# A change to a kernel

A Trainium2 kernel in raw Bass. Each change is traced through the code before it is run; then its result is given, and at the end why.

## The inputs

From the reference program:

~~~python
kernel_name = 'mk_xattn_ffn_d1_seqx_r4_4fec20'
~~~

The reference program's inputs, by name, type and shape:

~~~text
x: float32 [2, 1024, 256]
ctx_1024: float32 [2, 64, 256]
mask_BxS2_bk0: bool [2, 64]
L0_xattn_ln_x_w: float32 [256]
L0_xattn_ln_x_b: float32 [256]
L0_xattn_ln_l_w: float32 [256]
L0_xattn_ln_l_b: float32 [256]
L0_xattn_Wq: float32 [256, 512]
L0_xattn_Wkv: float32 [256, 1024]
L0_xattn_q_scale: float32 [64]
L0_xattn_k_scale: float32 [64]
L0_xattn_Wo: float32 [512, 256]
L0_xattn_ln_o_w: float32 [256]
L0_xattn_ln_o_b: float32 [256]
L0_ffn_router_w: float32 [256, 16]
L0_ffn_expert_bias: float32 [16]
L0_ffn_shared_w1: float32 [1, 256, 1024]
L0_ffn_shared_w2: float32 [1, 256, 1024]
L0_ffn_shared_w3: float32 [1, 1024, 256]
L0_ffn_routed_w1: float32 [16, 256, 256]
L0_ffn_routed_w2: float32 [16, 256, 256]
L0_ffn_routed_w3: float32 [16, 256, 256]
~~~

## The kernel

This version passes the check below. Parts that the changes do not touch are left out, as marked.

~~~python
from contextlib import ExitStack
import concourse.bass as bass
from concourse import mybir
F32 = mybir.dt.float32
F32R = mybir.dt.float32r
I32 = mybir.dt.int32
ACT = mybir.ActivationFunctionType
ALU = mybir.AluOpType
AX = mybir.AxisListType
B, S, D = 2, 1024, 256
M = 64
H, DH = 8, 64
INNER = H * DH
P = 128
DK = D // P
TQ = S // P
TK = TQ + 1
NT = B * TQ
BH = B * H
QC = 512
CH = S // QC
SCALE = 8.0
LN_EPS, L2_EPS = 1e-5, 1e-12
MASKED = -1e30
E, HID = 16, 256
SH = 1024
SU = SH // P
GR = 512
RCOL = 32
RT = P // RCOL
RR = TQ // RT
NG = NT * P // GR
TOP = 2
NS = (TOP * NT * P + E * (P - 1)) // P
NGAT = 3
FAR = 99.0
PAIRS = B * H // 2
NCH = PAIRS * CH
BATCH = 3
PHASES = TK // BATCH
RING = 3
# ... lines 42 to 48 stand in the diff
    eng.wait_ge(sem, value)
def build(nc, x, ctx, mask, ln_x_w, ln_x_b, ln_l_w, ln_l_b, wq, wkv, q_scale, k_scale, wo,
          ln_o_w, ln_o_b, router_w, expert_bias, sw1, sw2, sw3, rw1, rw2, rw3, out, dbg=None):
    es = ExitStack()
    def sb(name, shape, dt=F32, stack=es):
        return stack.enter_context(nc.sbuf_tensor(name, shape, dt))
    def sem(name):
# ... lines 56 to 61 stand in the diff
    zero = sb("zero", [P, 1])
    zrow = sb("zrow", [P, D])
    lnw = sb("lnw", [P, 2, 2, DK])
    qks = sb("qks", [P, 2])
    maskf = sb("maskf", [P, B])
    mask_i = sb("mask_i", [M, B], I32)
    maskrow_i = sb("maskrow_i", [P, B, M], I32)
    wr = sb("wr", [P, DK, RCOL])
    ebias = sb("ebias", [P, E])
    exps = sb("exps", [P, NS + 1], I32)
    posi = sb("posi", [P, NT, TOP], I32)
    gate = sb("gate", [P, NT, TOP])
    st = sb("st", [P, 2, 6])
    mv = sb("mv", [P, 2, 2])
    sd = sb("sd", [P, 2, 1])
    rs = sb("rs", [P, 2, 1])
    first = ExitStack()
    wqkv = sb("wqkv", [P, DK, 3 * INNER], stack=first)
    xin = sb("xin", [P, 2, D], stack=first)
    xn = sb("xn", [P, 2, D], stack=first)
    xn2 = sb("xn2", [P, 2, D], stack=first)
    xT = sb("xT", [P, 2, DK, P], stack=first)
    sq = sb("sq", [P, 2, INNER], stack=first)
    ssq = sb("ssq", [P, 2 * H], stack=first)
    nrm = sb("nrm", [P, 2 * H], stack=first)
    rnr = sb("rnr", [P, 2 * H], stack=first)
    first_end = nc.sbuf_bytes_remaining
    first.close()
# ... lines 90 to 95 left out
    gat = [sb(f"slot_result{i}", [P, TOP, D], stack=moe) for i in range(NGAT)]
    moe.close()
    early = ExitStack()
    prob = sb("prob", [P, PROBS, 2, QC], stack=early)
    early.enter_context(nc.sbuf_tensor("rest_of_first", [P, (nc.sbuf_bytes_remaining - first_end) // 4], F32))
    att = ExitStack()
    on = sb("on", [P, TQ, B, INNER], stack=att)
    kn = sb("kn", [P, TK, B, INNER], stack=att)
    vn = sb("vn", [P, TK, B, INNER], stack=att)
    k_hi, k_lo, q_hi, q_lo = [], [], [], []
    for i in range(2):
        k_hi.append(sb(f"k_hi{i}", [P, TK * P], F32R, att))
        k_lo.append(sb(f"k_lo{i}", [P, TK * P], F32R, att))
        q_hi.append(sb(f"q_hi{i}", [P, S], F32R, att))
        q_lo.append(sb(f"q_lo{i}", [P, S], F32R, att))
# ... lines 111 to 122 stand in the diff
    att_end = nc.sbuf_bytes_remaining
    att.close()
    ffn = ExitStack()
    w3r = sb("w3r", [P, E, HID // P, D], stack=ffn)
    x2 = sb("x2", [P, NT, D], stack=ffn)
    xf = sb("xf", [P, NT, D], stack=ffn)
    xfT = sb("xfT", [P, DK, NT * P], stack=ffn)
    w12r = sb("w12r", [P, E, DK, 2 * HID], stack=ffn)
# ... lines 131 to 137 stand in the diff
    W12_AT = 4 * (B * H * TQ * DH + 3 * NT * D)
    CST_AT = 4 * (TQ + 2 * TK) * B * INNER
    rt.enter_context(nc.sbuf_tensor("below_consts", [P, CST_AT // 4], F32))
    below_bytes = nc.sbuf_bytes_remaining
    wo_sb = sb("wo_sb", [P, INNER // P, D], stack=rt)
    lno = sb("lno", [P, 2, D], stack=rt)
    xres = sb("xres", [P, 2, 2, D], stack=rt)
    yn = sb("yn", [P, 2, D], stack=rt)
    cst_bytes = below_bytes - nc.sbuf_bytes_remaining
    onehot = [sb(f"onehot{k}", [P, NT, E], stack=rt) for k in range(TOP)]
    logits = sb("logits", [P, RR, B * P], stack=rt)
    score = sb("score", [P, NT, E], stack=rt)
    sel = sb("sel", [P, NT, E], stack=rt)
    work = [sb(f"work{k}", [P, NT, E], stack=rt) for k in range(2)]
    best = sb("best", [P, NT], stack=rt)
# ... lines 153 to 166 left out
    rt_bytes = below_bytes - nc.sbuf_bytes_remaining
    PER_E = 4 * DK * 2 * HID
    OVER_C = (CST_AT - W12_AT) // PER_E
    OVER_R = (CST_AT + cst_bytes - W12_AT) // PER_E
    OVER_END = -(-(CST_AT + rt_bytes - W12_AT) // PER_E)
    rt.close()
    early.close()
    bank = [es.enter_context(nc.psum_tensor(f"bank{i}", [P, 512], F32)) for i in range(8)]
    ident_made, ln_loaded, w_loaded = sem("ident_made"), sem("ln_weights_loaded"), sem("projections_loaded")
    consts_loaded, consts_made, masks_made = sem("consts_loaded"), sem("consts_made"), sem("masks_made")
    xs_zeroed = sem("xs_zeroed")
    x_loaded, x_used, var_ready, rs_ready = sem("x_loaded"), sem("x_used"), sem("var_ready"), sem("rs_ready")
    xnorm_ready, xt_turned, xT_ready = sem("xnorm_ready"), sem("xt_turned"), sem("xT_ready")
    q_made, k_made, v_made = sem("q_made"), sem("k_made"), sem("v_made")
    sq_ready, ssq_ready, nrm_ready = sem("sq_ready"), sem("ssq_ready"), sem("nrm_ready")
    q_used, k_used, v_used = sem("q_used"), sem("k_used"), sem("v_used")
    ring_made, ring_used, hi_ready = sem("ring_made"), sem("ring_used"), sem("hi_ready")
# ... lines 184 to 189 stand in the diff
    xf_ready, xf_turned, xf_moved = sem("xf_ready"), sem("xf_turned"), sem("xf_moved")
    logits_made, logits_ready, logits_turned = sem("logits_made"), sem("logits_ready"), sem("logits_turned")
    d_consts, score_ready, taken_ready, counts_made, routed = (sem("d_consts"), sem("score_ready"),
                                                              sem("taken_ready"), sem("counts_made"), sem("routed"))
    placed, gates_ready, scattered = sem("placed"), sem("gates_ready"), sem("scattered")
    w12s_loaded, w3s_loaded, wr_loaded = sem("w12s_loaded"), sem("w3s_loaded"), sem("routed_weights_loaded")
    hid_made, sil_ready, hid_ready, ysh_made, ysh_added = (sem("hid_made"), sem("sil_ready"), sem("hid_ready"),
                                                         sem("ysh_made"), sem("ysh_added"))
    slot_loaded = [sem(f"slot_loaded{i}") for i in range(4)]
    slot_turned, slotT_ready, w_placed, rh_made = (sem("slot_turned"), sem("slotT_ready"), sem("w_placed"),
                                                   sem("rh_made"))
    rsil_ready, rg_ready, ry_made, yo_ready = sem("rsil_ready"), sem("rg_ready"), sem("ry_made"), sem("yo_ready")
    yo_stored = [sem(f"yo_stored{i}") for i in range(2)]
    gathered = [sem(f"gathered{i}") for i in range(NGAT)]
    combined, out_stored = sem("combined"), sem("out_stored")
# ... lines 205 to 222 left out
    TURN_AT = {0: (0, 1), 1: (2, 3, 4)}
    K_LEFT, K_RIGHT, Q_LEFT, Q_RIGHT, K_CTX = range(TURNS)
    ring_at, ring_order = {}, []
    def ring_put(*key):
        ring_at[key] = len(ring_order)
        ring_order.append(key)
    def ring_rounds(i, numbers):
        for r in numbers:
            if r is not None:
                ring_put("piece", i, r, 0)
                ring_put("piece", i, r, 1)
    for g in range(TURNS):
        ring_put("turn", 0, g)
    ring_rounds(0, range(NROUND))
    for i in range(PAIRS):
        ring_put("neg", i)
        for f in range(CH * PHASES):
            if i + 1 < PAIRS:
                for g in TURN_AT.get(f, ()):
                    ring_put("turn", i + 1, g)
                ring_rounds(i + 1, ROUNDS.get(f, ()))
            if f == PHASES:
                ring_put("sum", 2 * i)
# ... lines 246 to 251 stand in the diff
    LOW, HIGH = slice(0, DH), slice(DH, P)
    GB = NG - 1
    FIRST = 2
    EARLY = FIRST
    COUNT_AT = 15
    def beside(n):
        t = FIRST + n // 2
        return t if n >= 0 and n % 2 == 0 and t < TQ else None
    def cbanks(t, late=False):
        i = 4 if t == 0 else 2 if t == EARLY and not late else 6
        return bank[i], bank[i + 1]
    block = es.enter_context(nc.Block())
    @block.sync
    def _(sp):
        c = consts_loaded
        def load_x(t, kind):
            wait(sp, x_used, t)
            for b in range(B):
                if kind == "latent":
# ... lines 271 to 277 left out
            sp.dma_start(wqkv[:, k, INNER:], wkv[k * P:(k + 1) * P, :]).then_inc(w_loaded, 16)
        for r in range(2):
            sp.dma_start(qks[r * DH:(r + 1) * DH, 0:1], q_scale.rearrange("(p a) -> p a", a=1)).then_inc(c, 16)
            sp.dma_start(qks[r * DH:(r + 1) * DH, 1:2], k_scale.rearrange("(p a) -> p a", a=1)).then_inc(c, 16)
        for b in range(B):
            sp.dma_start(mask_i[:, b:b + 1], mask[b, :].rearrange("(m a) -> m a", a=1)).then_inc(c, 16)
        for r in (0, DH):
            sp.dma_start(maskrow_i[r:r + 1, :, :], mask.rearrange("(a b) m -> a b m", a=1)).then_inc(c, 16)
        sp.dma_start(ebias[:, :], expert_bias.rearrange("(a d) -> a d", a=1).to_broadcast([P, E])).then_inc(c, 16)
        sp.dma_start(wr[:, :, 0:E], router_w.rearrange("(k p) e -> p k e", p=P)).then_inc(c, 16)
        with sp.Fori(1, TQ) as t:
            load_x(t, "latent")
        load_x(TQ, "context")
        sp.wait_ge(masks_made, 1)
        for s in range(NS):
# ... lines 293 to 298 stand in the diff
        sp.dma_start(lno[:, 1, :], ln_o_b.rearrange("(a d) -> a d", a=1).to_broadcast([P, D])).then_inc(c_loaded, 16)
        def load_res(t):
            wait(sp, xres_used, t - 1)
            for b in range(B):
# ... lines 303 to 308 stand in the diff
            load_res(t)
        def load_w12(e):
            sp.dma_start(w12r[:, e, :, 0:HID], rw1[e].rearrange("(k p) h -> p k h", p=P)).then_inc(wr_loaded, 16)
            sp.dma_start(w12r[:, e, :, HID:], rw2[e].rearrange("(k p) h -> p k h", p=P)).then_inc(wr_loaded, 16)
        with sp.Fori(0, OVER_C) as e:
            load_w12(e)
        with sp.Fori(OVER_END, E) as e:
            load_w12(e)
        sp.wait_ge(y_made, TQ)
        with sp.Fori(0, E) as e:
            sp.dma_start(w3r[:, e, :, :], rw3[e].rearrange("(k p) d -> p k d", p=P)).then_inc(wr_loaded, 16)
        sp.wait_ge(xf_ready, TQ)
        for e in range(OVER_C, OVER_R):
            load_w12(e)
        sp.wait_ge(gates_ready, 1)
# ... lines 324 to 326 left out
        def slot(s, i, c):
            if inside(s + 3):
                wait(sp, slot_turned, s)
# ... lines 330 to 345 left out
    def _(pool):
        g = nc.gpsimd
        g.memset(half[:, :, :], -0.5)
        g.memset(eps[:, :, :], LN_EPS)
        g.memset(ident[:, :], 0.0)
        g.memset(wr[:, :, E:], 0.0)
        g.drain()
        g.affine_select(out=ident[:, :], in_=ident[:, :], compare_op=ALU.not_equal, fill=1.0,
                        base=0, pattern=[[-1, P]], channel_multiplier=1)
        g.drain().then_inc(ident_made, 1)
        def deviations(made, count, ready):
            pool.wait_ge(made, count)
            g.tensor_tensor(sd[:, :, :], mv[:, :, 1:2], eps[:, :, :], ALU.add)
            g.drain()
            g.tensor_tensor(rs[:, :, :], sd[:, :, :], half[:, :, :], ALU.pow).then_inc(ready, 1)
# ... lines 361 to 367 stand in the diff
        g.memset(maskrow[:, :, :].bitcast(F32), 0.0)
        g.drain()
        def stage_a(t):
            deviations(var_ready, 2 * t + 3, rs_ready)
            if not (isinstance(t, int) and t == TQ - 1):
                deviations(var_ready, 2 * t + 4, rs_ready)
        stage_a(0)
        pool.wait_ge(consts_loaded, 16 * NC_CONST)
        g.tensor_scalar(maskf[0:M, :], mask_i[:, :], -1.0, -MASKED, ALU.add, ALU.mult)
        for r in (0, DH):
            g.drain()
            g.tensor_scalar(maskrow[r:r + 1, :, :], maskrow_i[r:r + 1, :, :], -1.0, -MASKED, ALU.add, ALU.mult)
            g.drain()
            g.memset(firstrow[r:r + 1, :].bitcast(F32), 1.0)
            g.drain()
        g.tensor_scalar(qks[:, 0:1], qks[:, 0:1], SCALE, None, ALU.mult)
        for r in (0, DH):
            g.affine_select(out=own_tile[:, :], in_=own_tile[:, :], compare_op=ALU.not_equal, fill=1.0,
                            base=-r, pattern=[[-1, TQ]], channel_multiplier=1)
            g.drain()
        g.drain().then_inc(masks_made, 1)
        with pool.Fori(1, TQ - 1) as t:
            stage_a(t)
# ... lines 391 to 397 stand in the diff
            for kt in range(2, ADDS):
                pool.wait_ge(probs_ready, 2 * (n + kt + 1))
                pool.wait_ge(summed, ADDS * m + kt - 1)
                g.tensor_tensor(acc[:, m % 2, :, :], acc[:, m % 2, :, :], prob[:, (n + kt) % PROBS, :, :],
                                ALU.add).then_inc(summed, 1)
            pool.wait_ge(tail_ready, m + 1)
            pool.wait_ge(summed, ADDS * (m + 1) - 1)
            g.tensor_tensor(acc[:, m % 2, :, :], acc[:, m % 2, :, :], tail[:, :, :], ALU.add).then_inc(summed, 1)
        pool.wait_ge(o_ready, NCH)
        g.memset(upper[:, :], 1.0)
        g.memset(allones[:, :], 1.0)
        g.iota(number_i[:, :], pattern=[[1, E]], base=-int(FAR), channel_multiplier=0)
        g.iota(slot_i[:, :], pattern=[[1, NS + 1]], base=0, channel_multiplier=0)
        g.drain()
        g.tensor_copy(number[:, :], number_i[:, :])
# ... lines 413 to 417 left out
        def add_bias(t):
            pool.wait_ge(xres_loaded[t % 2], 32 * (t // 2 + 1))
            g.tensor_tensor(xres[:, t % 2, :, :], xres[:, t % 2, :, :], lno[:, 1, :].unsqueeze(1).to_broadcast([P, 2, D]),
                            ALU.add).then_inc(xres_ready, 1)
# ... lines 422 to 436 left out
        for n in range(NT):
            wait(pool, combined, n - NGAT + 1)
# ... lines 439 to 443 left out
    def _(pe):
        mm_ = nc.tensor.matmul
        pe.wait_ge(ident_made, 1)
        def turn_x(t):
            pe.wait_ge(xnorm_ready, t + 1)
            for c in range(B):
                for k in range(DK):
                    last = nc.tensor.transpose(bank[c][:, k * P:(k + 1) * P], xn2[:, c, k * P:(k + 1) * P], ident[:, :])
                last.then_inc(xt_turned, 1)
        def project(n, c, j):
            made, used = ((q_made, q_used), (k_made, k_used), (v_made, v_used))[j]
            pe.wait_ge(xT_ready, n + 1)
            wait(pe, used, n - 1)
            for k in range(DK):
                last = mm_(bank[2 + 3 * c + j][:, :], xT[:, c, k, :], wqkv[:, k, j * INNER:(j + 1) * INNER],
# ... lines 459 to 461 left out
        def stage_a(t):
            for j in range(3):
                project(2 * t, 0, j)
            for j in range(2):
                project(2 * t + 1, 1, j)
            turn_x(t + 1)
            project(2 * t + 1, 1, 2)
        pe.wait_ge(w_loaded, 16 * 2 * DK)
        pair_loop(pe, stage_a, TQ)
        for c in range(B):
            for j in (1, 2):
                project(NT + c, c, j)
        pe.wait_ge(q_used, NT)
        pe.wait_ge(k_used, NT + B)
        pe.wait_ge(v_used, NT + B)
# ... lines 477 to 483 stand in the diff
            cols = slice(j * P, (j + 1) * P)
            src, first, n = {K_LEFT: (kn, 0, 4), K_RIGHT: (kn, 4, 4), K_CTX: (kn, TQ, 1),
                             Q_LEFT: (on, 0, 4), Q_RIGHT: (on, 4, 4)}[g]
            dst = ring_slot("turn", i, g)
            for a in range(n):
                last = nc.tensor.transpose(dst[:, a * P:(a + 1) * P], src[:, first + a, b, cols], ident[:, :])
            last.then_inc(ring_made, 1)
        def piece_round(i, r):
            p, b = i % 2, i // (PAIRS // B)
            two = [ring_slot("piece", i, r, h) for h in range(2)]
# ... lines 494 to 507 stand in the diff
                        start=True, stop=False, skip_group_check=True)
                for t in range(TQ):
                    for h, rows in enumerate((LOW, HIGH)):
                        last = mm_(two[h][:, t * M:(t + 1) * M], q_hi[p][rows, t * P:(t + 1) * P],
                                   k_hi[p][rows, S:S + M], start=False, stop=(t == TQ - 1), skip_group_check=True)
                        if t == TQ - 1:
                            last.then_inc(ring_made, 1)
        def turn_neg(i):
            dst = ring_slot("neg", i)
            pe.wait_ge(neg_ready, i + 1)
            nc.tensor.transpose(dst[:, 0:P], zneg[:, :, :].rearrange("p a d -> p (a d)"), ident[:, :])\
                .then_inc(ring_made, 1)
        def score_slot(i, s):
            p = i % 2
            c, kt = divmod(s, TK)
            n = SLOTS * i + s
            keys, queries = slice(kt * P, (kt + 1) * P), slice(c * QC, (c + 1) * QC)
# ... lines 525 to 531 stand in the diff
                        stop=False)
# ... lines 533 to 539 stand in the diff
        def weigh(n):
            m, kt = divmod(n, TK)
            i = m // CH
# ... lines 543 to 549 stand in the diff
            last.then_inc(pv_done, 1)
        def total(m):
# ... lines 552 to 558 stand in the diff
        for r in range(NROUND):
            piece_round(0, r)
        def stage_b(i):
            more = i + 1 < PAIRS
            turn_neg(i)
            for f in range(CH * PHASES):
                rounds = ROUNDS.get(f, (None,) * 4) if more else (None,) * 4
                if more:
                    for g in TURN_AT.get(f, ()):
                        turn_heads(i + 1, g)
                if rounds[0] is not None:
                    piece_round(i + 1, rounds[0])
                for a in range(BATCH):
                    score_slot(i, BATCH * f + a)
                    if rounds[a + 1] is not None:
                        piece_round(i + 1, rounds[a + 1])
                for a in range(BATCH):
                    n = SLOTS * i + BATCH * (f - 1) + a
                    if n >= 0:
                        weigh(n)
                if f == PHASES:
# ... lines 580 to 582 left out
        for i in range(PAIRS):
            stage_b(i)
        for a in range(BATCH):
            weigh(SLOTS * PAIRS - BATCH + a)
        total(NCH - 1)
        pe.wait_ge(o_ready, NCH)
        pe.wait_ge(c_loaded, 48)
        def project_o(t):
# ... lines 591 to 594 left out
            for c in range(B):
                for j in range(4):
                    last = mm_(cbanks(t)[0][:, c * D:(c + 1) * D], on[:, t, c, j * P:(j + 1) * P], wo_sb[:, j, :],
# ... lines 598 to 608 left out
        def route(r):
            pe.wait_ge(xf_moved, RT * (r + 1))
            pe.wait_ge(y_used, RT * (r + 1))
            for k in range(DK):
                for i in range(RT):
                    t = RT * r + i
                    last = mm_(bank[6][i * RCOL:(i + 1) * RCOL, 0:B * P], wr[:, k, :],
                               xfT[:, k, 2 * t * P:(2 * t + 2) * P], start=(k == 0), stop=(k == DK - 1))
            last.then_inc(logits_made, 1)
        def turn_logits():
            pe.wait_ge(logits_ready, RR)
            for r in range(RR):
                for c in range(B):
                    j = B * r + c
                    last = nc.tensor.transpose(bank[6][:, j * P:(j + 1) * P], logits[:, r, c * P:(c + 1) * P],
# ... lines 624 to 629 left out
        def count_tokens():
# ... lines 631 to 633 left out
            mm_(bank[6][:, 0:E], upper[:, :], taken[:, :], start=True, stop=True)
            mm_(bank[7][:, 0:E], allones[:, :], taken[:, :], start=True, stop=True).then_inc(counts_made, 1)
        def hidden(g, u):
            n = SU * g + u
            wait(pe, hid_ready, n - 1)
            for w in range(2):
                for k in range(DK):
                    last = mm_(bank[2 * (u % 2) + w][:, :], w12s[:, k, w, u * P:(u + 1) * P],
                               xfT[:, k, bass.ds(g * GR, GR)], start=(k == 0), stop=(k == DK - 1))
            last.then_inc(hid_made, 1)
        def down(g, u, beside_pair=None):
            pe.wait_ge(hid_ready, SU * g + u + 1)
            if u == 0:
                wait(pe, ysh_added, g)
                pe.wait_ge(w3s_loaded, 16)
            for j in range(4):
                if j == 2 and beside_pair is not None:
                    turn_xf(beside_pair)
                last = mm_(bank[4 + j // 2][:, (j % 2) * D:(j % 2 + 1) * D], gsh[:, u % 2, j * P:(j + 1) * P],
# ... lines 653 to 681 left out
        def turn_slot(s, i, c):
            pe.wait_ge(slot_loaded[c % 4], 16 * (i + c // 4 + 1))
            for k in range(DK):
                last = nc.tensor.transpose(bank[c % 2][:, k * P:(k + 1) * P], xsl[:, c % 4, k * P:(k + 1) * P],
                                           ident[:, :])
            last.then_inc(slot_turned, 1)
        def slot_hidden(s, p):
            pe.wait_ge(slotT_ready, s + 1)
            pe.wait_ge(w_placed, s + 1)
            wait(pe, rg_ready, s - 1)
            for j in range(2 * HID // P):
                for k in range(DK):
                    last = mm_(bank[2 + p][:, j * P:(j + 1) * P], w_slot[:, p, k, j * P:(j + 1) * P], xsT[:, p, k, :],
                               start=(k == 0), stop=(k == DK - 1))
            last.then_inc(rh_made, 1)
        def slot_down(s, p):
            e = nc.tensor.value_load(exps[0:1, bass.ds(s, 1)], min_val=0, max_val=E - 1)
            pe.wait_ge(rg_ready, s + 1)
            wait(pe, yo_ready, s - 1)
            for k in range(HID // P):
                last = mm_(bank[6 + p][:, 0:D], rgT[:, p, k * P:(k + 1) * P], w3r[:, e, k, :],
# ... lines 703 to 716 left out
    def _(act):
        a = nc.scalar.activation
        for kind, vecs in enumerate(((ln_l_w, ln_l_b), (ln_x_w, ln_x_b))):
            for i, vec in enumerate(vecs):
                for k in range(DK):
                    act.dma_start(lnw[:, kind, i, k:k + 1],
                                  vec[k * P:(k + 1) * P].rearrange("(p a) -> p a", a=1)).then_inc(ln_loaded, 16)
        def affine(n, c, kind):
            act.wait_ge(xt_turned, n + 1)
            wait(act, v_made, n - 1)
            for k in range(DK):
                last = a(xT[:, c, k, :], bank[c][:, k * P:(k + 1) * P], ACT.Identity,
                         scale=lnw[:, kind, 0, k:k + 1], bias=lnw[:, kind, 1, k:k + 1])
            last.then_inc(xT_ready, 1)
        def square(n, c, i):
            wait(act, ssq_ready, n)
            act.wait_ge((q_made, k_made)[i], n + 1)
            a(sq[:, i, :], bank[2 + 3 * c + i][:, :], ACT.Square).then_inc(sq_ready, 1)
        def keep_v(t, n, c):
            act.wait_ge(v_made, n + 1)
            a(vn[:, t, c, :], bank[4 + 3 * c][:, :], ACT.Copy).then_inc(v_used, 1)
# ... lines 738 to 763 left out
        def round_heads(i, g):
            p = i % 2
            u = ring_at[("turn", i, g)]
            act.wait_ge(ring_made, u + 1)
            if g in (Q_LEFT, Q_RIGHT):
                cols = slice((g - Q_LEFT) * QC, (g - Q_LEFT + 1) * QC)
                last = a(q_hi[p][:, cols], ring_bank(u)[:, :], ACT.Copy, scale=qks[:, 0:1])
            else:
                cols = slice(S, S + P) if g == K_CTX else slice(g * QC, (g + 1) * QC)
                last = a(k_hi[p][:, cols], ring_bank(u)[:, 0:cols.stop - cols.start], ACT.Copy, scale=qks[:, 1:2])
            last.then_inc(hi_ready, 1)
        def exponentials(i, s):
            n = SLOTS * i + s
            kt = s % TK
            old = n - PROBS
            wait(act, pv_done, old + 1)
            if old >= 0:
                m, k = divmod(old, TK)
                if k < ADDS:
                    act.wait_ge(summed, ADDS * m + max(k, 1))
                else:
                    act.wait_ge(tail_ready, m + 1)
            bias = maskf[:, i // (PAIRS // B):i // (PAIRS // B) + 1] if kt == TK - 1 else zero[:, :]
# ... lines 787 to 800 stand in the diff
            act.wait_ge(xf_turned, t + 1)
            src = cbanks(t, True)[1][:, :].rearrange("p (c k n) -> p k c n", c=B, k=DK)
            dst = xfT[:, :, 2 * t * P:(2 * t + 2) * P].rearrange("p k (c n) -> p k c n", c=B)
            a(dst, src, ACT.Copy).then_inc(xf_moved, 1)
        def copy_logits(r):
            act.wait_ge(logits_made, r + 1)
            a(logits[:, r, :], bank[6][:, 0:B * P], ACT.Copy).then_inc(logits_ready, 1)
        def make_scores():
            act.wait_ge(logits_turned, 1)
            for r in range(RR):
                src = bank[6][:, B * r * P:B * (r + 1) * P].rearrange("p (c i e) -> p i c e", c=B, e=RCOL)
                dst = score[:, RT * B * r:RT * B * (r + 1), :].rearrange("p (i c) e -> p i c e", c=B)
                last = a(dst, src[:, :, :, 0:E], ACT.Sigmoid)
            last.then_inc(score_ready, 1)
        for t in range(FIRST):
            copy_xfT(t)
        def shared(g):
            for u in range(SU):
# ... lines 819 to 825 left out
                wait(act, hid_ready, n - 1)
                a(sil[:, u % 2, :], bank[2 * (u % 2)][:, :], ACT.Silu).then_inc(sil_ready, 1)
# ... lines 828 to 831 left out
        def copy_slotT(s, p):
            act.wait_ge(slot_turned, s + 1)
            a(xsT[:, p, :, :], bank[p][:, 0:D].rearrange("p (k n) -> p k n", k=DK), ACT.Copy).then_inc(slotT_ready, 1)
        def slot_silu(s, p):
            act.wait_ge(rh_made, s + 1)
            wait(act, rg_ready, s - 1)
            a(sil[:, p, 0:HID], bank[2 + p][:, 0:HID], ACT.Silu).then_inc(rsil_ready, 1)
        def copy_result(s, p, before):
            act.wait_ge(ry_made, s + 1)
            wait(act, yo_stored[p], 16 * before)
            a(yo[:, p, :], bank[6 + p][:, 0:D], ACT.Copy).then_inc(yo_ready, 1)
# ... lines 843 to 854 left out
    def _(dve):
# ... lines 856 to 864 left out
        def normalise(dst, src, done):
            for c in range(B):
                last = v.tensor_scalar(dst(c), src(c), mv[:, c, 0:1], rs[:, c, :], ALU.subtract, ALU.mult)
            last.then_inc(done, 1)
        def sum_squares(n, latent, sq_at):
            for j, i in enumerate((0, 1) if latent else (1,)):
                dve.wait_ge(sq_ready, sq_at + j + 1)
                last = v.tensor_reduce(ssq[:, i * H:(i + 1) * H], sq[:, i, :].rearrange("p (h d) -> p h d", d=DH),
                                       AX.X, ALU.add)
            last.then_inc(ssq_ready, 1)
        def divide_qk(t, n, c, latent):
# ... lines 876 to 878 left out
            v.reciprocal(rnr[:, :], rnr[:, :])
            v.drain()
            for i, used, dst in ((0, q_used, on), (1, k_used, kn)) if latent else ((1, k_used, kn),):
                rows = dst[:, t, c, :].rearrange("p (h d) -> p h d", d=DH)
                v.tensor_tensor(rows, bank[2 + 3 * c + i][:, :].rearrange("p (h d) -> p h d", d=DH),
                                rnr[:, i * H:(i + 1) * H].unsqueeze(2).to_broadcast([P, H, DH]),
                                ALU.mult).then_inc(used, 1)
# ... lines 886 to 921 left out
        def split_heads(i, g):
            p = i % 2
            u = ring_at[("turn", i, g)]
            dve.wait_ge(hi_ready, TURNS * i + g + 1)
            if g in (Q_LEFT, Q_RIGHT):
                cols = slice((g - Q_LEFT) * QC, (g - Q_LEFT + 1) * QC)
                hi, lo, scale = q_hi[p], q_lo[p], qks[:, 0:1]
            else:
                cols = slice(S, S + P) if g == K_CTX else slice(g * QC, (g + 1) * QC)
                hi, lo, scale = k_hi[p], k_lo[p], qks[:, 1:2]
            v.scalar_tensor_tensor(lo[:, cols], ring_bank(u)[:, 0:cols.stop - cols.start], scale, hi[:, cols],
                                   ALU.mult, ALU.subtract).then_inc(ring_used, 1)
        def reduce_round(i, r):
            for h in range(2):
                u = ring_at[("piece", i, r, h)]
                dve.wait_ge(ring_made, u + 1)
                if r < CH * TQ:
                    t, c = divmod(r, CH)
                    v.tensor_reduce(mx[:, h, t, c:c + 1], ring_bank(u)[:, :], AX.X, ALU.max).then_inc(ring_used, 1)
                else:
                    v.tensor_reduce(mx[:, h, :, CH], ring_bank(u)[:, :].rearrange("p (t m) -> p t m", m=M), AX.X,
                                    ALU.max).then_inc(ring_used, 1)
        def negate(i):
            v.drain()
            v.tensor_reduce(mm[:, :, :], mx[:, :, :, :], AX.X, ALU.max)
            v.drain()
            if i:
                dve.wait_ge(ring_made, ring_at[("neg", i - 1)] + 1)
            v.tensor_scalar(zneg[:, :, 0:TQ], mm[:, :, :], -1.0, None, ALU.mult).then_inc(neg_ready, 1)
        def keep_neg(i):
            u = ring_at[("neg", i)]
            dve.wait_ge(ring_made, u + 1)
            wait(dve, scores_made, 2 * SLOTS * i)
            for z, done in enumerate((neg_row, ring_used)):
                n = TQ // CH
                v.tensor_tensor(neg_max[:, z * QC:(z + 1) * QC].rearrange("p (t c) -> p t c", c=P),
                                ring_bank(u)[:, 0:P].unsqueeze(1).to_broadcast([P, n, P]),
# ... lines 959 to 980 stand in the diff
            reduce_round(0, r)
        negate(0)
        def stage_b(i):
            more = i + 1 < PAIRS
            for f in range(CH * PHASES):
                if f == 0:
                    keep_neg(i)
                    if i:
                        add_tail(2 * i - 1)
                if f == PHASES:
                    add_tail(2 * i)
                if more:
                    for g in TURN_AT.get(f, ()):
                        split_heads(i + 1, g)
# ... lines 995 to 1004 stand in the diff
            stage_b(i)
        add_tail(NCH - 1)
        divide(NCH - 1)
        v.drain()
        dve.wait_ge(c_loaded, 48)
        def product(g, u):
            n = SU * g + u
            dve.wait_ge(sil_ready, n + 1)
            v.tensor_tensor(gsh[:, u % 2, :], sil[:, u % 2, :], bank[2 * (u % 2) + 1][:, :], ALU.mult).then_inc(hid_ready, 1)
        def add_shared(g):
            dve.wait_ge(ysh_made, g + 1)
            for j in range(2):
                rows = x2[:, 4 * g + 2 * j:4 * g + 2 * j + 2, :]
                last = v.tensor_tensor(rows, bank[4 + j][:, :].rearrange("p (c d) -> p c d", c=2), rows, ALU.add)
            last.then_inc(ysh_added, 1)
            v.drain()
        def stage_c(t):
# ... lines 1022 to 1024 left out
            for c in range(B):
                last = v.scalar_tensor_tensor(yn[:, c, :], y(c), mv[:, c, 0:1], lno[:, 0, :], ALU.subtract, ALU.mult)
# ... lines 1027 to 1030 left out
            for c in range(B):
                last = v.scalar_tensor_tensor(x2[:, 2 * t + c, :], yn[:, c, :], rs[:, c, :], xres[:, t % 2, c, :],
                                              ALU.mult, ALU.add)
# ... lines 1034 to 1055 left out
        def over_tiles(ap):
            return ap.unsqueeze(1).to_broadcast([P, NT, E])
        def over_experts(ap):
            return ap.unsqueeze(2).to_broadcast([P, NT, E])
        v.tensor_tensor(sel[:, :, :], score[:, :, :], over_tiles(ebias[:, :]), ALU.add)
        v.drain()
        for k in range(TOP):
# ... lines 1063 to 1066 left out
            v.tensor_tensor(work[0][:, :, :], work[0][:, :, :], over_tiles(number[:, :]), ALU.mult)
# ... lines 1068 to 1073 left out
            if k < TOP - 1:
                v.scalar_tensor_tensor(sel[:, :, :], onehot[k][:, :, :], MASKED, sel[:, :, :], ALU.mult, ALU.add)
                v.drain()
        v.tensor_tensor(work[0][:, :, :], onehot[0][:, :, :], onehot[1][:, :, :], ALU.add)
        v.drain()
        v.tensor_reduce(taken[:, :], work[0][:, :, :].rearrange("p n e -> p e n"), AX.X, ALU.add).then_inc(taken_ready, 1)
# ... lines 1080 to 1083 left out
        while step < NT:
            v.tensor_copy(work[1 - src][:, 0:step, :], work[src][:, 0:step, :])
            v.tensor_tensor(work[1 - src][:, step:NT, :], work[src][:, step:NT, :], work[src][:, 0:NT - step, :], ALU.add)
            v.drain()
            src, step = 1 - src, 2 * step
        before = work[src]
        shared_product()
        dve.wait_ge(counts_made, 1)
        v.tensor_scalar(tiles_f[:, :], bank[7][:, 0:E], float(P - 1), None, ALU.add)
# ... lines 1093 to 1102 left out
        while step < E:
            v.tensor_copy(ends[1 - src][:, 0:step], ends[src][:, 0:step])
            v.tensor_tensor(ends[1 - src][:, step:E], ends[src][:, step:E], ends[src][:, 0:E - step], ALU.add)
# ... lines 1106 to 1111 left out
        v.tensor_scalar(offs[:, :], offs[:, :], float(P), None, ALU.mult)
        v.drain()
        v.tensor_tensor(offs[:, :], offs[:, :], bank[6][:, 0:E], ALU.add)
        v.drain()
        v.tensor_tensor(before[:, :, :], before[:, :, :], over_tiles(offs[:, :]), ALU.add)
        v.drain()
        for k in range(TOP):
            v.tensor_tensor(sel[:, :, :], onehot[k][:, :, :], before[:, :, :], ALU.mult)
            v.drain()
            v.tensor_reduce(posf[:, :], sel[:, :, :], AX.X, ALU.add)
# ... lines 1122 to 1126 left out
        v.tensor_tensor(passed[:, :, :], end[0:1, :].unsqueeze(1).to_broadcast([1, NS + 1, E]),
                        slot_f[:, :].unsqueeze(2).to_broadcast([1, NS + 1, E]), ALU.is_le)
        v.drain()
        v.tensor_reduce(passed_sum[:, :], passed[:, :, :], AX.X, ALU.add)
# ... lines 1131 to 1136 left out
        for k in range(TOP):
            v.tensor_tensor(work[0][:, :, :], onehot[k][:, :, :], score[:, :, :], ALU.mult)
            v.drain()
            v.tensor_reduce(gate[:, :, k], work[0][:, :, :], AX.X, ALU.add)
# ... lines 1141 to 1147 left out
        def slot_product(s, p):
            dve.wait_ge(rsil_ready, s + 1)
            wait(dve, ry_made, s - 1)
            v.tensor_tensor(rgT[:, p, :], sil[:, p, 0:HID], bank[2 + p][:, HID:], ALU.mult).then_inc(rg_ready, 1)
# ... lines 1152 to 1161 left out
        def combine(n):
            dve.wait_ge(gathered[n % NGAT], 32 * (n // NGAT + 1))
            for k in range(TOP):
                last = v.scalar_tensor_tensor(x2[:, n, :], gat[n % NGAT][:, k, :], gate[:, n, k:k + 1], x2[:, n, :],
                                              ALU.mult, ALU.add)
# ... lines 1167 to 1186 left out
def kernel(**inputs):
# ... lines 1188 to 1192 left out
    for name in _INS:
# ... lines 1194 to 1197 left out
        args.append(nc.dram_tensor(f"in_{name}", a.shape, mybir.dt.from_np(a.dtype), kind="ExternalInput").ap())
    out = nc.dram_tensor("out", (B, S, D), F32, kind="ExternalOutput").ap()
# ... lines 1200 to 1202 left out
~~~

## The check

Each version is built for the chip and then run in the instruction-level simulator with its race detector on. The run must end, and the outputs must be finite and agree with the reference within bounds. A version can fail by a data race, a semaphore race, a deadlock, NaN or inf, wrong values, a read of memory that it has not written, or a refusal by the build. The simulator fills memory that was never written with NaN and refuses most reads of bytes that still belong to an earlier tile.

## Change 1, to the kernel above

~~~diff
--- before.py
+++ after.py
@@ -42,7 +42,8 @@
 SLOTS = CH * TK
 PROBS = 2 * BATCH
 TURNS = 5
-ADDS = TK - 2
+LAST = 3
+ADDS = TK - LAST
 def wait(eng, sem, value):
     if isinstance(value, int) and value <= 0:
         return
@@ -56,6 +57,7 @@
         return es.enter_context(nc.semaphore(name))
     xs_dram = nc.dram_tensor("slot_rows", (NS * P, D), F32, kind="Internal").ap()
     ys_dram = nc.dram_tensor("slot_results", (NS * P, D), F32, kind="Internal").ap()
+    rec_dram = nc.dram_tensor("row_sum_reciprocals", (2, 2 * QC), F32, kind="Internal").ap()
     ident = sb("ident", [P, P])
     half = sb("half", [P, 2, 1])
     eps = sb("eps", [P, 2, 1])
@@ -111,12 +113,14 @@
     neg_max = sb("neg_max", [P, S], F32R, att)
     acc = sb("acc", [P, 2, 2, QC], stack=att)
     tail = sb("tail", [P, 2, QC], stack=att)
-    rec = sb("rec", [P, QC], stack=att)
+    rec = sb("rec", [P, 2, QC], stack=att)
+    o_raw = sb("o_raw", [P, 2, QC], stack=att)
+    spread = sb("spread", [P, 2 * QC // P], stack=att)
+    spread_rec = sb("spread_rec", [P, 2 * QC // P], stack=att)
     zneg = sb("zneg", [P, 2, DH], stack=att)
     maskrow = sb("maskrow", [P, B, M], F32R, att)
     firstrow = sb("firstrow", [P, P], F32R, att)
     ones_r = sb("ones_r", [P, P], F32R, att)
-    ones = sb("ones", [P, DH], stack=att)
     mx = sb("mx", [P, 2, TQ, CH + 1], stack=att)
     mm = sb("mm", [P, 2, TQ], stack=att)
     own_tile = sb("own_tile", [P, TQ], stack=att)
@@ -131,7 +135,8 @@
     w3s = sb("w3s", [P, SU, D], stack=ffn)
     sil = sb("sil", [P, 2, GR], stack=ffn)
     gsh = sb("gsh", [P, 2, GR], stack=ffn)
-    assert nc.sbuf_bytes_remaining <= att_end
+    if nc.sbuf_bytes_remaining > att_end:
+        ffn.enter_context(nc.sbuf_tensor("rest_of_att", [P, (nc.sbuf_bytes_remaining - att_end) // 4], F32))
     w12s = sb("w12s", [P, DK, 2, SH], stack=ffn)
     ffn.close()
     rt = ExitStack()
@@ -184,6 +189,8 @@
     neg_ready, neg_row = sem("neg_ready"), sem("neg_row")
     scores_made, probs_ready, pv_done = sem("scores_made"), sem("probs_ready"), sem("pv_done")
     summed, tail_ready, o_ready = sem("summed"), sem("tail_ready"), sem("o_ready")
+    sum_kept, o_kept, sum_spread = sem("sum_kept"), sem("o_kept"), sem("sum_spread")
+    rec_ready, rec_stored, rec_loaded = sem("rec_ready"), sem("rec_stored"), sem("rec_loaded")
     c_loaded, xres_ready, xres_used = sem("c_loaded"), sem("xres_ready"), sem("xres_used")
     xres_loaded = [sem(f"xres_loaded{i}") for i in range(2)]
     y_made, y_used, cvar_ready, crs_ready = sem("y_made"), sem("y_used"), sem("cvar_ready"), sem("crs_ready")
@@ -246,6 +253,10 @@
             if f == 0 and i:
                 ring_put("sum", 2 * i - 1)
     ring_put("sum", NCH - 1)
+    def ring_freed(n):
+        return sum(key[0] != "sum" for key in ring_order[:n])
+    def ring_kept(n):
+        return sum(key[0] == "sum" for key in ring_order[:max(n, 0)])
     def ring_bank(u):
         return bank[4 + u % RING]
     O_BANK = 7
@@ -293,6 +304,22 @@
             sp.dma_start(xs_dram[s * P:(s + 1) * P, :], zrow[:, :]).then_inc(xs_zeroed, 16)
         for w, src in enumerate((sw1, sw2)):
             sp.dma_start(w12s[:, :, w, :], src[0].rearrange("(k p) h -> p k h", p=P)).then_inc(w12s_loaded, 16)
+        def spread_sums(m):
+            sp.wait_ge(sum_kept, m + 1)
+            wait(sp, rec_ready, m)
+            for rows in (LOW, HIGH):
+                sp.dma_start(spread[rows, :], rec[rows.start:rows.start + 1, m % 2, :]
+                             .rearrange("a (p c) -> a p c", c=2 * QC // P)).then_inc(sum_spread, 16)
+        def repeat_rec(m):
+            sp.wait_ge(rec_ready, m + 1)
+            sp.dma_start(rec_dram[m % 2, :].rearrange("(p c) -> p c", p=P), spread_rec[:, :]).then_inc(rec_stored, 16)
+            sp.wait_ge(rec_stored, 16 * (m + 1))
+            for h, rows in enumerate((LOW, HIGH)):
+                sp.dma_start(rec[rows, m % 2, :], rec_dram[m % 2:m % 2 + 1, h * QC:(h + 1) * QC].to_broadcast([DH, QC]))\
+                    .then_inc(rec_loaded, 16)
+        for m in range(NCH - 3):
+            spread_sums(m)
+            repeat_rec(m)
         sp.wait_ge(scores_made, 2 * SLOTS * (PAIRS - 1))
         sp.dma_start(wo_sb[:, :, :], wo.rearrange("(k p) d -> p k d", p=P)).then_inc(c_loaded, 16)
         sp.dma_start(lno[:, 0, :], ln_o_w.rearrange("(a d) -> a d", a=1).to_broadcast([P, D])).then_inc(c_loaded, 16)
@@ -303,6 +330,9 @@
                 sp.dma_start(xres[:, t % 2, b, :], x[b, bass.ds(t * P, P), :]).then_inc(xres_loaded[t % 2], 16)
         load_res(0)
         load_res(1)
+        for m in range(NCH - 3, NCH - 1):
+            spread_sums(m)
+            repeat_rec(m)
         sp.wait_ge(o_ready, NCH)
         sp.dma_start(w3s[:, :, :], sw3[0].rearrange("(u p) d -> p u d", p=P)).then_inc(w3s_loaded, 16)
         for t in range(2, TQ):
@@ -361,7 +391,7 @@
         deviations(var_ready, 1, rs_ready)
         deviations(var_ready, 2, rs_ready)
         g.memset(firstrow[:, :].bitcast(F32), 0.0)
-        for buf, value in ((maskf, MASKED), (zrow, 0.0), (own_tile, 0.0), (zero, 0.0), (ones, 1.0)):
+        for buf, value in ((maskf, MASKED), (zrow, 0.0), (own_tile, 0.0), (zero, 0.0)):
             g.memset(buf[:, :], value)
         g.memset(zneg[:, :, :], 0.0)
         g.memset(ones_r[:, :].bitcast(F32), 1.0)
@@ -391,7 +421,8 @@
         stage_a(TQ - 1)
         for m in range(NCH):
             n = TK * m
-            wait(pool, o_ready, m - 1)
+            if m >= 2:
+                pool.wait_ge(ring_made, ring_at[("sum", m - 2)] + 1)
             pool.wait_ge(probs_ready, 2 * (n + 2))
             g.tensor_tensor(acc[:, m % 2, :, :], prob[:, n % PROBS, :, :], prob[:, (n + 1) % PROBS, :, :],
                             ALU.add).then_inc(summed, 1)
@@ -477,7 +508,9 @@
         pe.wait_ge(masks_made, 1)
         def ring_slot(*key):
             u = ring_at[key]
-            wait(pe, ring_used, u + 1 - RING)
+            if u >= RING:
+                wait(pe, ring_used, ring_freed(u + 1 - RING))
+                wait(pe, sum_kept, ring_kept(u + 1 - RING))
             return ring_bank(u)
         def turn_heads(i, g):
             b, j = divmod(i, PAIRS // B)
@@ -494,14 +527,14 @@
             if r < CH * TQ:
                 t, c = divmod(r, CH)
                 if r == 0:
-                    pe.wait_ge(ring_used, ring_at[("turn", i, Q_LEFT)] + 1)
+                    pe.wait_ge(ring_used, ring_freed(ring_at[("turn", i, Q_LEFT)] + 1))
                 if t == TQ // 2 and c == 0:
-                    pe.wait_ge(ring_used, ring_at[("turn", i, Q_RIGHT)] + 1)
+                    pe.wait_ge(ring_used, ring_freed(ring_at[("turn", i, Q_RIGHT)] + 1))
                 for h, rows in enumerate((LOW, HIGH)):
                     mm_(two[h][:, :], q_hi[p][rows, t * P:(t + 1) * P], k_hi[p][rows, c * QC:(c + 1) * QC],
                         start=True, stop=True).then_inc(ring_made, 1)
             else:
-                pe.wait_ge(ring_used, ring_at[("turn", i, K_CTX)] + 1)
+                pe.wait_ge(ring_used, ring_freed(ring_at[("turn", i, K_CTX)] + 1))
                 for h, rows in enumerate((LOW, HIGH)):
                     mm_(two[h][:, :].rearrange("p (t m) -> p t m", m=M), firstrow[rows, :],
                         maskrow[rows, b, :].unsqueeze(1).to_broadcast([DH, TQ, M]),
@@ -525,7 +558,7 @@
             two = bank[2 * (n % 2)], bank[2 * (n % 2) + 1]
             wait(pe, probs_ready, 2 * (n - 1))
             if s == 0:
-                pe.wait_ge(ring_used, ring_at[("turn", i, K_CTX)] + 1)
+                pe.wait_ge(ring_used, ring_freed(ring_at[("turn", i, K_CTX)] + 1))
             for lhs, rhs in ((k_hi[p], q_hi[p]), (k_hi[p], q_lo[p]), (k_lo[p], q_hi[p])):
                 for h, rows in enumerate((LOW, HIGH)):
                     mm_(two[h][:, :], lhs[rows, keys], rhs[rows, queries], start=(lhs is k_hi[p] and rhs is q_hi[p]),
@@ -533,7 +566,7 @@
             if s == 0:
                 pe.wait_ge(neg_row, i + 1)
             if s == TK:
-                pe.wait_ge(ring_used, ring_at[("neg", i)] + 1)
+                pe.wait_ge(ring_used, ring_freed(ring_at[("neg", i)] + 1))
             for h, rows in enumerate((LOW, HIGH)):
                 mm_(two[h][:, :], ones_r[rows, :], neg_max[rows, queries], start=False, stop=True)\
                     .then_inc(scores_made, 1)
@@ -543,7 +576,7 @@
             b, j = divmod(i, PAIRS // B)
             pe.wait_ge(probs_ready, 2 * (n + 1))
             if kt == 0:
-                wait(pe, o_ready, m)
+                wait(pe, o_kept, m)
             for h, rows in enumerate((LOW, HIGH)):
                 last = mm_(bank[O_BANK][rows, :], vn[:, kt, b, (2 * j + h) * DH:(2 * j + h + 1) * DH],
                            prob[:, n % PROBS, h, :], start=(kt == 0), stop=(kt == TK - 1))
@@ -552,7 +585,7 @@
             dst = ring_slot("sum", m)
             pe.wait_ge(summed, ADDS * (m + 1))
             for h, rows in enumerate((LOW, HIGH)):
-                last = mm_(dst[rows, :], ones[:, :], acc[:, m % 2, h, :], start=True, stop=True)
+                last = mm_(dst[rows, :], ones_r[:, 0:DH].bitcast(F32), acc[:, m % 2, h, :], start=True, stop=True)
             last.then_inc(ring_made, 1)
         for g in range(TURNS):
             turn_heads(0, g)
@@ -787,14 +820,28 @@
             for h in range(2):
                 act.wait_ge(scores_made, 2 * n + h + 1)
                 a(prob[:, n % PROBS, h, :], bank[2 * (n % 2) + h][:, :], ACT.Exp, bias=bias).then_inc(probs_ready, 1)
+        def keep_sum(m):
+            u = ring_at[("sum", m)]
+            act.wait_ge(ring_made, u + 1)
+            wait(act, o_ready, m - 1)
+            a(rec[:, m % 2, :], ring_bank(u)[:, :], ACT.Copy).then_inc(sum_kept, 1)
+        def keep_o(m):
+            act.wait_ge(pv_done, TK * (m + 1))
+            a(o_raw[:, m % 2, :], bank[O_BANK][:, :], ACT.Copy).then_inc(o_kept, 1)
         for g in range(TURNS):
             round_heads(0, g)
         def stage_b(i):
             for s in range(SLOTS):
-                if s % BATCH == 0 and i + 1 < PAIRS:
-                    for g in TURN_AT.get(s // BATCH, ()):
+                f, a_ = divmod(s, BATCH)
+                m = 2 * i - 1 if f == 1 else 2 * i if f == PHASES + 1 else -1
+                if a_ == 0 and m >= 0:
+                    keep_sum(m)
+                if a_ == 0 and i + 1 < PAIRS:
+                    for g in TURN_AT.get(f, ()):
                         round_heads(i + 1, g)
                 exponentials(i, s)
+                if a_ == 0 and m >= 0:
+                    keep_o(m)
         for i in range(PAIRS):
             stage_b(i)
         def copy_xfT(t):
@@ -959,22 +1006,33 @@
                                 own_tile[:, z * n:(z + 1) * n].unsqueeze(2).to_broadcast([P, n, P]),
                                 ALU.mult).then_inc(done, 1)
         def add_tail(m):
-            n = TK * m + TK - 2
+            n = TK * m + ADDS
             dve.wait_ge(probs_ready, 2 * (n + 2))
             wait(dve, summed, ADDS * m)
-            v.tensor_tensor(tail[:, :, :], prob[:, n % PROBS, :, :], prob[:, (n + 1) % PROBS, :, :],
-                            ALU.add).then_inc(tail_ready, 1)
+            v.tensor_tensor(tail[:, :, :], prob[:, n % PROBS, :, :], prob[:, (n + 1) % PROBS, :, :], ALU.add)
+            v.drain()
+            dve.wait_ge(probs_ready, 2 * (n + LAST))
+            v.tensor_tensor(tail[:, :, :], tail[:, :, :], prob[:, (n + 2) % PROBS, :, :], ALU.add).then_inc(tail_ready, 1)
         def divide(m):
             i, c = divmod(m, CH)
             b, j = divmod(i, PAIRS // B)
-            u = ring_at[("sum", m)]
-            dve.wait_ge(ring_made, u + 1)
-            v.reciprocal(rec[:, :], ring_bank(u)[:, :]).then_inc(ring_used, 1)
-            v.drain()
-            dve.wait_ge(pv_done, TK * (m + 1))
-            v.tensor_tensor(on[:, 4 * c:4 * c + 4, b, j * P:(j + 1) * P],
-                            bank[O_BANK][:, :].rearrange("p (t q) -> p t q", q=P),
-                            rec[:, :].rearrange("p (t q) -> p t q", q=P), ALU.mult).then_inc(o_ready, 1)
+            if m == NCH - 1:
+                u = ring_at[("sum", m)]
+                dve.wait_ge(ring_made, u + 1)
+                v.reciprocal(rec[:, m % 2, :], ring_bank(u)[:, :])
+                v.drain()
+                dve.wait_ge(pv_done, TK * (m + 1))
+                o = bank[O_BANK][:, :]
+            else:
+                dve.wait_ge(rec_loaded, 32 * (m + 1))
+                dve.wait_ge(o_kept, m + 1)
+                o = o_raw[:, m % 2, :]
+            v.tensor_tensor(on[:, 4 * c:4 * c + 4, b, j * P:(j + 1) * P], o.rearrange("p (t q) -> p t q", q=P),
+                            rec[:, m % 2, :].rearrange("p (t q) -> p t q", q=P), ALU.mult).then_inc(o_ready, 1)
+        def invert_sums(m):
+            dve.wait_ge(sum_spread, 32 * (m + 1))
+            wait(dve, rec_stored, 16 * m)
+            v.reciprocal(spread_rec[:, :], spread[:, :]).then_inc(rec_ready, 1)
         for g in range(TURNS):
             split_heads(0, g)
         for r in range(NROUND):
@@ -995,10 +1053,11 @@
                     for r in ROUNDS.get(f, ()):
                         if r is not None:
                             reduce_round(i + 1, r)
-                if f == PHASES:
-                    divide(2 * i)
-                if f == 0 and i:
-                    divide(2 * i - 1)
+                for m, first in ((2 * i - 1, 0), (2 * i, PHASES)):
+                    if f == first + 1 and m >= 0:
+                        invert_sums(m)
+                    if f == first + 2 and m >= 0:
+                        divide(m)
             if more:
                 negate(i + 1)
         for i in range(PAIRS):
~~~

### Trace

1. Hunks, in the diff's order.
   - `LAST = 3`, `ADDS = TK - LAST`: 9 - 3 = 6 (was 7).
   - New DRAM `rec_dram` [2, 1024].
   - `att` stack: `rec` doubled; `o_raw`, `spread`, `spread_rec` added; `ones` removed.
   - `ffn`: the assert becomes a pad `rest_of_att`.
   - Six semaphores added.
   - `ring_freed` and `ring_kept` count ring entries.
   - SP: `spread_sums` and `repeat_rec`, for m = 0..12, then 13..14.
   - Pool: memset of `ones` dropped; the acc guard is now on `ring_made`.
   - PE: ring waits recounted, `o_kept` guards bank 7, `total` uses `ones_r` bitcast.
   - ACT: `keep_sum`, `keep_o`.
   - DVE: three-way `add_tail`, new `divide`, `invert_sums`, new places in `stage_b`.

2. Adds per chunk. Pool adds kt 0+1, then `range(2, ADDS)` gives kt 2..5, then the tail: 1+4+1 = 6 increments. kt=5 waits 6m+4; the tail add waits 6m+5; `total` waits 6(m+1). All agree.
   `add_tail` takes n = 9m+6, so slots 6, 7 and 8. The second add reads `tail` after `v.drain()` and waits `2 * (n + LAST)` = 2(9m+9). The tail is free when summed reaches 6m. Every slot is counted once.

3. Prob ring of 6. `exponentials` with old k=5 waits summed 6m+5; k=6, 7, 8 wait `tail_ready` m+1. Could ACT wait on a tail that needs its own later work? Old k=6 belongs to slot kt=3 of the next chunk, after all nine probs of chunk m. For m=2i-1 DVE adds the tail at f=0 and ACT needs it at slot 3 (f=1). For m=2i: f=3 against slot 12 (f=4). No cycle.

4. Ring counts. DVE increments `ring_used` for turns, pieces and negs only, in ring order; sums are now freed by ACT's `sum_kept`. The entry u-3 is covered by `ring_freed(u+1-RING)` or by `ring_kept(u+1-RING)`. Direct waits on turn and neg entries use `ring_freed(... + 1)`. `ring_made` still counts all entries.
   Let sum 2i-1 sit at s. Turns 2, 3, 4 follow at s+1, s+2, s+3, and the last waits `sum_kept`. ACT runs `keep_sum` before `round_heads` in f=1, so it does not wait behind that turn. After sum 2i at f=3, the fourth-phase pieces need `keep_sum(2i)`, which is first in ACT's f=4. The order closes.
   In stage 7 the entries are neg 7, sums 13, 14, 15; sum 15 waits only for neg 7's slot.

5. Bank 7. `keep_o(m)` waits `pv_done` 9(m+1), and `weigh` at kt=0 waits `o_kept` m. For m=2i, PE's first weigh is in f=1 after scores 3, 4, 5. Score 5 needs probs through slot 3, and ACT's `keep_o(2i-1)` stands right after slot 3. No loop. Chunk 15's first weigh needs 15 keeps, and `keep_o(14)` in stage 7 f=4 gives them. Bank 7 of chunk 15 is read by DVE alone, after `pv_done` 144.

6. Double buffers. `keep_sum(m)` waits `o_ready` m-1, so divides through m-2 have finished and rec[m%2] is free. `keep_o(m)` follows it on the same queue, and the same wait protects o_raw[m%2]. acc[m%2] is rewritten by Pool only after `ring_made` shows `total(m-2)` complete.

7. DMA chain for m. SP waits `sum_kept` m+1 and `rec_ready` m, then issues two DMAs into `spread`. DVE waits `sum_spread` 32(m+1), the full amount for both. The Trainium skill's DMA page warns that two in-flight DMAs sharing a semaphore can meet a partial count. Here chunk m+1's DMAs start only after `rec_ready` m+1, so nothing else can fill the count.
   `repeat_rec` stores, waits `rec_stored` 16(m+1), then loads. That is the completion wait the skill's DMA page demands for a dependent DMA. Overwriting rec rows 0 and 64 comes after their reads: sum_spread, then DVE, then `rec_ready`.
   rec_dram[m%2] was last read for m-2. `divide(m-2)` waited for it before `invert_sums(m)`: odd m inverts at f=1 and divides at f=2, even m at f=4 and f=5. `spread_rec` is guarded by `rec_stored` 16m. `divide(m)` waits `rec_loaded` 32(m+1), and loads m+1 need the later `invert_sums(m+1)`.

8. Values and shapes. Row 0 of `rec` holds head 0's 512 sums, row 64 head 1's, since `total` writes both halves. `spread` has 8 columns; 64 × 8 = 512 per half. Flat `spread_rec` is 1024 with head h at h·512, matching the loads. Could the SBUF source [1,64,8] break the rule that partitions come from dim 0? Dim 0 has count 1 and later dims stay in one row of 512, so it is legal. The destination is [64,8], a rank different from the source; the element counts agree. Whether the builder insists on equal ranks is not printed, so some risk stays.

9. Does SP block? After m=12 (sum in stage 6, f=3) it waits `scores_made` 252, met when stage 6's scores end. `wo_sb` and the rest load over pair buffer 0, idle in stage 7; `load_res(0/1)` have waits at or below 0. Then m=13, 14 follow. DVE stalls in f=1 and f=2 for chunk 13, but SP's work ahead of chunk 13 needs nothing from that stage's DVE. `o_ready` reaches 16 with `divide(15)`, which reads the sum bank directly, after `ring_made`.

10. `total` operands: `ones_r` bitcast to F32 with F32 `acc`. Pool fills all 128 columns of `ones_r` with 1.0 before `masks_made`. Types match.

11. Space, bytes per partition.
    - Base tensors: 512+8+8+4+1024+32+8+8+8+512+256+64+192+128+128+48+16+8+8 = 2972.
    - First region: 12288+4×2048+4096+192 = 24768 (prob 24576 plus filler).
    - Att: 106496 + 34816 + 4096 + 8192 + 4096 + 4096 + 4096 + 64 + 4×512 + 192 + 64 + 32 = 168288.
    - Ffn before w12s: 147456+8192+4096+4096 = 163840, so the pad is 4448.
    - w12s: 16384.

    Total 2972+24768+168288+16384 = 212412. The Trainium skill's SBUF page gives about 208 KiB usable, 212992, leaving 580. Rounding tensors to 32 bytes adds 228 in the base and still fits; rounding to 64 would not. The allocator's rounding is not shown.

12. Overlays. w12s starts past all of att, so its early load touches nothing live. w3s covers acc and part of tail, loaded after `o_ready` 16, by when both are consumed. sil and gsh cover rec and part of o_raw, written only in the later phase. The old att assert's purpose is met by the pad.

13. Weighing: waits, buffers and counts all close. The riskiest new access is the broadcast load into `rec` over the row just spread, closed by `sp.wait_ge(rec_ready, m + 1)` behind DVE's `sum_spread` wait. What remains is a build refusal, from the narrow space margin or the rank difference in `spread_sums`. Neither is shown to happen, so a pass is forecast.

Verdict before the run: it passes the check (chance of passing: 83 in 100).

### Result

The version passed the check. It also gave the right result on a Trainium2 chip.

## Why change 1 passed

A near version deadlocked:

~~~text
DeadlockException: Deadlock detected!
simulate(): machine quiescent with 46 timeline(s) still parked — deadlock:
  core 0 I-152: parked on SemWait { wait: SyncWait { sync_type: semaphore, id: 134, ant_name: Some("sum_kept"), wait_mode: sem_ge_imm, wait_value: Some(2), wait_reg: None }, receive_overhead_ns: 0 }
  core 0 I-1848: parked on SemWait { wait: SyncWait { sync_type: semaphore, id: 134, ant_name: Some("sum_kept"), wait_mode: sem_ge_imm, wait_value: Some(2), wait_reg: None }, receive_overhead_ns: 29 }
~~~

From that version to this one:

~~~diff
--- before.py
+++ after.py
@@ -834,10 +834,10 @@
             for s in range(SLOTS):
                 f, a_ = divmod(s, BATCH)
+                m = 2 * i - 1 if f == 1 else 2 * i if f == PHASES + 1 else -1
+                if a_ == 0 and m >= 0:
+                    keep_sum(m)
                 if a_ == 0 and i + 1 < PAIRS:
                     for g in TURN_AT.get(f, ()):
                         round_heads(i + 1, g)
-                m = 2 * i - 1 if f == 1 else 2 * i if f == PHASES + 1 else -1
-                if a_ == 0 and m >= 0:
-                    keep_sum(m)
                 exponentials(i, s)
                 if a_ == 0 and m >= 0:
~~~

The easiest place to break was the ring of three banks, because ACT now frees the "sum" slots. Let sum 2i-1 be entry s. It is put at the end of f == 0, so turns 2, 3, 4 of f == 1 are s+1, s+2, s+3. The last one, K_CTX, reuses the bank of s, and PE must pass `wait(pe, sum_kept, ring_kept(u + 1 - RING))` first. ACT's `round_heads` for that turn waits `ring_made` for the same turn.

The line that keeps this right is `keep_sum(m)`, placed before the `round_heads` loop. `keep_sum` then waits for PE's earlier `total` and, through `wait(act, o_ready, m - 1)`, for DVE's divides up to chunk m-2, but not for the K_CTX turn.

The near version called `keep_sum` after that loop. At i = 1, PE needs `sum_kept` 2 (sums 0 and 1) before the K_CTX turn of pair 2; ACT waits for that turn before it would keep sum 1. The message shows two waits on `sum_kept` with value 2. Likely one is PE's `ring_slot` and the other SP's `spread_sums(1)`; it does not name the engines. The rule is from the code: a queue runs in order, so a release must not stand behind a wait that depends on it.

The trace in hindsight. The forecast was right. Step 4 decided it: it found that the turn at s+3 waits for `sum_kept` and that ACT keeps the sum before `round_heads`. Its remark on fourth-phase pieces rested on `ROUNDS`, whose lines are left out.

Step 12 is false in "w3s covers acc": w3s spans att bytes 147456 to 155648 and acc 145408 to 153600, so it covers 6144 of acc's 8192 bytes. Its list for sil also leaves out the last 2048 bytes of tail. The `o_ready` wait still protects them.

The result settles two doubts: the build accepts the differing ranks in `spread_sums`, and the space fits. Step 11's total, 212412 bytes, recounts correctly; the allocator's rounding stays unprinted.

To carry over. When the release of a ring slot moves to another engine, find the entry that reuses the slot and check that the releasing instruction stands, on its own queue, before any wait for that entry.
